# Moving the last chunk's group-0 normalisation from Pool to the vector engine, and issuing powers 4 to 7 together on Pool

A Trainium2 kernel in raw Bass, reviewed for correctness before it was run.

## The reference

~~~python
import numpy as np
import jax
import jax.numpy as jnp
def _softmax(x, axis=-1):
    return jax.nn.softmax(x, axis=axis)
def _gelu(x):
    return jax.nn.gelu(x, approximate=True)
def _silu(x):
    return jax.nn.silu(x)
def _sigmoid(x):
    return jax.nn.sigmoid(x)
def _layernorm(x, axis=-1, eps=1e-05):
    m = jnp.mean(x, axis=axis, keepdims=True)
    v = jnp.var(x, axis=axis, keepdims=True)
    return (x - m) / jnp.sqrt(v + eps)
def _scatter_add(tgt, idx, src, axis=0):
    return tgt.at[idx].add(src)
def _segment_sum(src, seg, n):
    return jax.ops.segment_sum(src, seg, n)
kernel_name = 'mk_sandwich_d1_jaxref_r2_48c96b'
def setup_inputs(seed: int=0):
    np.random.seed(seed)
    _w = jnp.asarray
    def _L0_attn_setup():
        import jax, jax.numpy as jnp
        import numpy as np
        N = 64
        H = 512
        L = 1024
        BATCH = 8
        def _dplr_kernel(Bc, Cc, Pc, Qc, Lam, step, seq_len):
            z = jnp.exp(-2j * jnp.pi * jnp.arange(seq_len) / seq_len).astype(jnp.complex64)
            g = 2.0 / step * (1.0 - z) / (1.0 + z)
            cden = 1.0 / (g[:, None] - Lam[None, :])
            k00 = jnp.einsum('hn,ln->hl', Cc * Bc, cden)
            k01 = jnp.einsum('hn,ln->hl', Cc * Pc, cden)
            k10 = jnp.einsum('n,ln->l', Qc * Bc, cden)
            k11 = jnp.einsum('n,ln->l', Qc * Pc, cden)
            at_roots = 2.0 / (1.0 + z) * (k00 - k01 * (k10 / (1.0 + k11)))
            return jnp.fft.ifft(at_roots, axis=-1).real
        key = jax.random.key(seed)
        ks = jax.random.split(key, 12)
        s = 1.0 / np.sqrt(N)
        n = jnp.arange(N, dtype=jnp.float32)
        return {'r': jax.random.normal(ks[0], (BATCH, L, H), dtype=jnp.float32), 'B_re': jax.random.normal(ks[1], (N,), dtype=jnp.float32) * s, 'B_im': jax.random.normal(ks[2], (N,), dtype=jnp.float32) * s, 'C_re': jax.random.normal(ks[3], (H, N), dtype=jnp.float32) * s, 'C_im': jax.random.normal(ks[4], (H, N), dtype=jnp.float32) * s, 'P_re': jax.random.normal(ks[5], (N,), dtype=jnp.float32) * s, 'P_im': jax.random.normal(ks[6], (N,), dtype=jnp.float32) * s, 'Q_re': jax.random.normal(ks[7], (N,), dtype=jnp.float32) * s, 'Q_im': jax.random.normal(ks[8], (N,), dtype=jnp.float32) * s, 'diag_re': -0.5 * jnp.ones((N,), dtype=jnp.float32), 'diag_im': jnp.pi * (n - N / 2.0), 'step': jnp.array([0.001], dtype=jnp.float32), 'D': jnp.zeros((1,), dtype=jnp.float32)}
    _L0_attn_in = _L0_attn_setup()
    def _L0_ffn_setup():
        import jax, jax.numpy as jnp
        import numpy as np
        from jax import lax
        T, B, I, M, O = (128, 64, 512, 512, 512)
        def _xavier(key, shape):
            fan_out, fan_in = shape
            limit = float(np.sqrt(6.0 / (fan_in + fan_out)))
            return jax.random.uniform(key, shape, jnp.float32, -limit, limit)
        key = jax.random.key(seed)
        ks = jax.random.split(key, 9)
        x = jax.random.normal(ks[0], (T, B, I), jnp.float32)
        return {'x': x, 'wf': _xavier(ks[1], (M, I)), 'uf': _xavier(ks[2], (M, M)), 'bf': jnp.zeros((M,), jnp.float32), 'wi': _xavier(ks[3], (M, I)), 'ui': _xavier(ks[4], (M, M)), 'bi': jnp.zeros((M,), jnp.float32), 'wc': _xavier(ks[5], (M, I)), 'uc': _xavier(ks[6], (M, M)), 'bc': jnp.zeros((M,), jnp.float32), 'wo': _xavier(ks[7], (O, I)), 'uo': _xavier(ks[8], (O, M)), 'bo': jnp.zeros((O,), jnp.float32), 'in_c': jnp.zeros((M,), jnp.float32)}
    _L0_ffn_in = _L0_ffn_setup()
    _d = {'L0_attn_r': _L0_attn_in['r'], 'L0_attn_B_re': _L0_attn_in['B_re'], 'L0_attn_B_im': _L0_attn_in['B_im'], 'L0_attn_C_re': _L0_attn_in['C_re'], 'L0_attn_C_im': _L0_attn_in['C_im'], 'L0_attn_P_re': _L0_attn_in['P_re'], 'L0_attn_P_im': _L0_attn_in['P_im'], 'L0_attn_Q_re': _L0_attn_in['Q_re'], 'L0_attn_Q_im': _L0_attn_in['Q_im'], 'L0_attn_diag_re': _L0_attn_in['diag_re'], 'L0_attn_diag_im': _L0_attn_in['diag_im'], 'L0_attn_step': _L0_attn_in['step'], 'L0_attn_D': _L0_attn_in['D'], 'L0_ffn_wf': _L0_ffn_in['wf'], 'L0_ffn_uf': _L0_ffn_in['uf'], 'L0_ffn_bf': _L0_ffn_in['bf'], 'L0_ffn_wi': _L0_ffn_in['wi'], 'L0_ffn_ui': _L0_ffn_in['ui'], 'L0_ffn_bi': _L0_ffn_in['bi'], 'L0_ffn_wc': _L0_ffn_in['wc'], 'L0_ffn_uc': _L0_ffn_in['uc'], 'L0_ffn_bc': _L0_ffn_in['bc'], 'L0_ffn_wo': _L0_ffn_in['wo'], 'L0_ffn_uo': _L0_ffn_in['uo'], 'L0_ffn_bo': _L0_ffn_in['bo'], 'L0_ffn_in_c': _L0_ffn_in['in_c']}
    _x0 = _d['L0_attn_r']
    _d['L0_attn_r'] = jax.random.normal(jax.random.fold_in(jax.random.key(seed), 1), (8, 2048, 512), dtype=_x0.dtype)
    del _x0
    return _d
def reference(L0_attn_r, L0_attn_B_re, L0_attn_B_im, L0_attn_C_re, L0_attn_C_im, L0_attn_P_re, L0_attn_P_im, L0_attn_Q_re, L0_attn_Q_im, L0_attn_diag_re, L0_attn_diag_im, L0_attn_step, L0_attn_D, L0_ffn_wf, L0_ffn_uf, L0_ffn_bf, L0_ffn_wi, L0_ffn_ui, L0_ffn_bi, L0_ffn_wc, L0_ffn_uc, L0_ffn_bc, L0_ffn_wo, L0_ffn_uo, L0_ffn_bo, L0_ffn_in_c):
    def _L0_attn_ref(r, B_re, B_im, C_re, C_im, P_re, P_im, Q_re, Q_im, diag_re, diag_im, step, D):
        import jax, jax.numpy as jnp
        import numpy as np
        N = 64
        H = 512
        L = 1024
        BATCH = 8
        def _dplr_kernel(Bc, Cc, Pc, Qc, Lam, step, seq_len):
            z = jnp.exp(-2j * jnp.pi * jnp.arange(seq_len) / seq_len).astype(jnp.complex64)
            g = 2.0 / step * (1.0 - z) / (1.0 + z)
            cden = 1.0 / (g[:, None] - Lam[None, :])
            k00 = jnp.einsum('hn,ln->hl', Cc * Bc, cden)
            k01 = jnp.einsum('hn,ln->hl', Cc * Pc, cden)
            k10 = jnp.einsum('n,ln->l', Qc * Bc, cden)
            k11 = jnp.einsum('n,ln->l', Qc * Pc, cden)
            at_roots = 2.0 / (1.0 + z) * (k00 - k01 * (k10 / (1.0 + k11)))
            return jnp.fft.ifft(at_roots, axis=-1).real
        step_c = jnp.maximum(step[0], 1e-06)
        Bc = B_re + 1j * B_im
        Cc = C_re + 1j * C_im
        Pc = P_re + 1j * P_im
        Qc = Q_re + 1j * Q_im
        Lam = diag_re + 1j * diag_im
        seq_len = r.shape[1]
        K = _dplr_kernel(Bc, Cc, Pc, Qc, Lam, step_c, seq_len)
        nfft = 2 * seq_len
        Kf = jnp.fft.rfft(K, n=nfft, axis=-1)
        uf = jnp.fft.rfft(r, n=nfft, axis=1)
        h1 = jnp.fft.irfft(uf * Kf.T[None], n=nfft, axis=1)[:, :seq_len]
        y1 = h1 + D[0] * r
        return jax.nn.gelu(y1, approximate=False)
    def _L0_ffn_ref(x, wf, uf, bf, wi, ui, bi, wc, uc, bc, wo, uo, bo, in_c):
        import jax, jax.numpy as jnp
        import numpy as np
        from jax import lax
        T, B, I, M, O = (128, 64, 512, 512, 512)
        def _xavier(key, shape):
            fan_out, fan_in = shape
            limit = float(np.sqrt(6.0 / (fan_in + fan_out)))
            return jax.random.uniform(key, shape, jnp.float32, -limit, limit)
        batch = x.shape[1]
        c0 = jnp.broadcast_to(in_c, (batch, in_c.shape[0]))
        def step(c, xt):
            ft = jax.nn.sigmoid(xt @ wf.T + c @ uf.T + bf)
            it = jax.nn.sigmoid(xt @ wi.T + c @ ui.T + bi)
            gt = jnp.tanh(xt @ wc.T + c @ uc.T + bc)
            c = ft * c + it * gt
            return (c, None)
        c_final, _ = lax.scan(step, c0, x)
        h = jnp.tanh(jnp.einsum('tbi,oi->tbo', x, wo) + c_final @ uo.T + bo)
        return h
    x = L0_attn_r
    x = x + _layernorm(_L0_attn_ref(_layernorm(x, axis=-1), L0_attn_B_re, L0_attn_B_im, L0_attn_C_re, L0_attn_C_im, L0_attn_P_re, L0_attn_P_im, L0_attn_Q_re, L0_attn_Q_im, L0_attn_diag_re, L0_attn_diag_im, L0_attn_step, L0_attn_D), axis=-1)
    x = x + _layernorm(_L0_ffn_ref(_layernorm(x, axis=-1), L0_ffn_wf, L0_ffn_uf, L0_ffn_bf, L0_ffn_wi, L0_ffn_ui, L0_ffn_bi, L0_ffn_wc, L0_ffn_uc, L0_ffn_bc, L0_ffn_wo, L0_ffn_uo, L0_ffn_bo, L0_ffn_in_c), axis=-1)
    return x
_drawn_inputs = setup_inputs
def setup_inputs(seed=0):
    import zlib
    import numpy as np
    out = dict(_drawn_inputs(seed))
    spreads = {'L0_attn_diag_re': (-0.5, 0.2),
     'L0_ffn_bf': (0.0, 0.664),
     'L0_ffn_bi': (0.0, 0.591),
     'L0_ffn_bc': (0.0, 0.1),
     'L0_ffn_bo': (0.0, 0.1),
     'L0_ffn_in_c': (0.0, 0.8)}
    factors = {'L0_attn_P_re': 3.212, 'L0_attn_P_im': 3.288, 'L0_attn_Q_re': 3.388, 'L0_attn_Q_im': 3.861}
    for name, (base, spread) in spreads.items():
        noise = np.random.default_rng([zlib.crc32(name.encode()), seed]).standard_normal(out[name].shape)
        drawn = base * np.exp(spread * noise) if base else spread * noise
        out[name] = jnp.asarray(drawn.astype(out[name].dtype))
    for name, factor in factors.items():
        out[name] = (out[name] * factor).astype(out[name].dtype)
    return out
~~~

## The kernel before

This version passed the check below.

Parts that the change does not touch are left out, as marked.

~~~python
import numpy as np
import concourse.bass as bass
from concourse import mybir
from contextlib import ExitStack
F32 = mybir.dt.float32
F16 = mybir.dt.float16
I32 = mybir.dt.int32
ALU = mybir.AluOpType
ACT = mybir.ActivationFunctionType
AX = mybir.AxisListType
MUL, ADD, SUB, MAX = ALU.mult, ALU.add, ALU.subtract, ALU.max
L, B, H, N = 2048, 8, 512, 64
NK = 16
G = 32
NG = H // G
EPS = 1e-5
WORDS = 53204
BACK = 2.0 ** -6
SM_PB = 0
SM_STEP = SM_PB + 8 * 65
SM_D = SM_STEP + 1
SM_BIAS = SM_D + 1
SM_INC = SM_BIAS + 12
SM_BO = SM_INC + 4
SM_COS = SM_BO + 512
SM_SIN = SM_COS + 16
SM_ID = SM_SIN + 16
SM_DM = SM_ID + 128
SM_ONE = SM_DM + 64
SM_MH = SM_ONE + 128
SM_END = SM_MH + 1
KERNEL = {n: i + 1 for i, n in enumerate("ksum inv0 e0t inv1 V Gp kv kdg kdg2".split())}
KERNEL.update({n: i + 1 for i, n in enumerate("id64 dr2 di2 OE0 OE1 V2 Gs".split())})
PARTS = [(0, 0), (0, 1), (1, 0)]
# ... lines 35 to 52 left out
TODO = {2: "inverse0", 3: "square0", 4: "square1", 5: "square2", 6: "square3", 7: "square4", 8: "square5", 9: "square6", 10: "square7", 11: "parts"}
PIECES_0 = [(-1, 0, G)] + [(k, 0, G) for k in range(5)] + [(5, 0, 16), (5, 16, 32)] + [(6, 8 * i, 8 * i + 8) for i in range(4)]
PIECES = PIECES_0[:6] + [(5, a, b) for a, b in ((0, 12), (12, 24), (24, 32))] + [(6, a, b) for a, b in ((0, 6), (6, 12), (12, 17), (17, 22), (22, 27), (27, 32))]
NP = len(PIECES)
CONVS = [2] * 16
CONV_AT = [range(sum(CONVS[:j]), sum(CONVS[:j + 1])) for j in range(16)]
NORM_FIRST = [0, 4, 1, 5, 2, 6, 7]
EARLY = {10: (0, 1, 2), 11: (3, 4), 12: (5, 6, 7), 13: (8, 9), 14: (10, 11), 15: (12, 13)}
EARLY_ACT = {11: (0, 1, 2, 3, 4), 12: (5, 6, 7), 13: (8, 9), 14: (10, 11), 15: (12, 13)}
# ... lines 62 to 106 left out
WEIGHTS_AT = weight_places()
# ... lines 108 to 112 left out
NU = 32
GROUPS = 6 * NU
PAIRS = 64
POOL_PAIRS = PAIRS - 3
TOTAL = GROUPS + PAIRS
PROD = {1: (0, 0, 0, 0), 2: (1, 0, 2, 1), 3: (2, 3, 2, 6), 4: (6, 1, 2, 2), 5: (3, 2, 0, 3), 6: (4, 2, 2, 4), 7: (5, 3, 0, 5)}
CHUNKS = (0, 2, 1, 3)
ORDER = [(b, j) for b in range(7) for j in (0, 1)] + [(7, 0), (0, 2), (7, 1), (0, 3)] + [(b, j) for b in range(1, 8) for j in (2, 3)]
# ... lines 121 to 127 left out
JORDER = (2, 3, 0, 1)
BORDER = (7, 0, 1, 2, 3, 4, 5, 6)
LAST_AT = tuple(GROUPS + 16 * i - 2 for i in range(4))
# ... lines 131 to 134 left out
LOADED = [U for U in range(NU) if U % 8 or U >= 16]
def state_parts(u):
    return 6 * (u + 1) - 3 * (sum(unit(v)[0] == 7 for v in range(u + 1)))
STEADY = {
# ... lines 139 to 141 left out
SPECIAL = {
# ... lines 143 to 161 left out
POOL_SUMS = (1, 2, 16, 17, 18, 19)
# ... lines 163 to 172 left out
DVE_AT, ACT_AT = prep_schedule("dve"), prep_schedule("act")
NZ, NRB, NXR = 5, 6, 4
def s4_lstm_program(nc, x, xr, xg, wts, cst, small, four, out):
    ctx = ExitStack()
    with ctx:
        big = ctx.enter_context(nc.sbuf_tensor("big", [128, WORDS], F32))
        bank = [ctx.enter_context(nc.psum_tensor(f"bank{i}", [128, 512], F32)) for i in range(8)]
        kpad = nc.dram_tensor("kpad", (H, 256), F32, kind="Internal")
        yd = nc.dram_tensor("yd", (NG, 128, B, NK, G), F32, kind="Internal").ap()
        wg = nc.dram_tensor("wg", (7, 128, 2, 7, 512), F16, kind="Internal").ap()
        wd = nc.dram_tensor("wd", (128, 2, 4, 512), F16, kind="Internal").ap()
        accd = nc.dram_tensor("accd", (3, 128, 512), F32, kind="Internal").ap()
        xtd = nc.dram_tensor("xtd", (NU - 2, 128, 4, 2, 4, 256), F16, kind="Internal").ap()
        x1d = nc.dram_tensor("x1d", (NU, 2, 128, 2, 512), F32, kind="Internal").ap()
        cfd = nc.dram_tensor("cfd", (2, 128, 4096), F16, kind="Internal").ap()
        names = ("sm cst four kp xt0 xt1 xt2 u00 u01 u02 u03 u10 u11 u12 u13 u20 u21 u22 u23 T0 T1 T2 y0 y1 w wd wu "
                 "pl dv ac pk ak_ it2 den1 den2 dr di E sig1 sig2 sig3 sig4 E0 neg ET CF fac e0 sq sqo as_ ak kw "
                 "KL kd kmax kmx Gm C16 gs kparts kscl C16h "
                 "rows aggr sqs var eps mv "
                 "sub nrm subc nrmc stin st sthi stlo om omhi omlo cv gl "
                 "w_max w_m w_t w_scl w_sum w_hi w_lo acc accs "
                 "wx wc "
# ... lines 195 to 198 left out
        s = {n: ctx.enter_context(nc.semaphore(f"s_{n}")) for n in names}
        for i in range(NXR):
            s[f"xr{i}"] = ctx.enter_context(nc.semaphore(f"s_xr{i}"))
        for i in range(NRB):
            s[f"rb{i}"] = ctx.enter_context(nc.semaphore(f"s_rb{i}"))
# ... lines 204 to 209 left out
        def bc(ap, n):
            return ap.unsqueeze(2).to_broadcast([128, ap.shape[1], n])
        def bm(ap, n):
            return ap.unsqueeze(1).to_broadcast([128, n, ap.shape[1]])
        sm = take(SM_END)
        invS = take(4)
# ... lines 216 to 222 left out
        Gm = take(128)
        mv = take(256).rearrange("p (t s) -> p t s", s=2)
        scale = take(16)
        M, T, u, X = [None] * 2, [None] * 3, [None] * 3, [None] * 2
# ... lines 227 to 249 left out
        Y = [take(4096).rearrange("p (b k h) -> p b k h", b=8, k=16) for _ in range(2)]
# ... lines 251 to 274 left out
        EL = take(2048).rearrange("p (k n) -> p k n", k=16)
        KL = take(2048).rearrange("p (k n) -> p k n", k=16)
        ET = KL
# ... lines 278 to 283 left out
        CF = take(4)
        hc = take(6)
        Er2 = take(256).rearrange("p (a n) -> p a n", a=2)
        EE = [take(256).rearrange("p (a n) -> p a n", a=2) for _ in range(2)]
        LT = take(512).rearrange("p (a n) -> p a n", a=4)
        OE = take(512).rearrange("p (a f s) -> p a f s", a=2, f=2)
        V = take(128)
# ... lines 291 to 297 left out
        PB = sm[:, SM_PB:SM_PB + 520].rearrange("p (r n) -> p r n", r=8)
# ... lines 299 to 314 left out
        E0 = EE[0][:, 0, :]
        mvk = mv.rearrange("p (k b) s -> p k b s", b=8)
        xv = xr
        FOUR = [(o_, f) for o_ in range(2) for f in range(2)]
        bS, bM, bC = bank[0:2], bank[2:4], bank[4:7]
        NC = len(bC)
# ... lines 321 to 330 left out
        WX, WC = [quarters(a) for a in wx_at], [quarters(a) for a in wc_at]
# ... lines 332 to 336 left out
        cf = [f32(a, 2048).rearrange("p (q a t) -> p q a t", q=4, a=2) for a in (t0_at + 4096, t1_at)]
        cc = [f16(y0_at + 3584 * i, 3584).rearrange("p (q l a t) -> p q l a t", q=7, l=2, a=2) for i in range(2)]
        Sc = [f32(a, 512).rearrange("p (a t) -> p a t", a=2) for a in (t2_at + 5376, win_at + 3584)]
        zt = [f32(a, 1024).rearrange("p (q t) -> p q t", q=4) for a in (x1_at, x1_at + 1024, y0_at + 7168)]
        x0 = [f32(x0_at + 512 * c, 512) for c in range(4)]
        xs0 = [f32(keep + 512 * r, 512) for r in range(3)] + [acc]
        fbs = f32(x0_at + 2048, 1536).rearrange("p (g h) -> p g h", g=3)
        Uo = f16(m0_at, 2048).rearrange("p (l k o) -> p l k o", l=2, k=4)
        Wq = [quarters(t0_at + 4096 + 1792 * l) for l in range(2)]
        xu_at = [u1_at, u1_at + 3584, t2_at, t0_at]
        xu0 = [f16(a, 1024).rearrange("p (l k t) -> p l k t", l=2, k=4) for a in xu_at]
        xu23 = [f16(a + 1024, 2048).rearrange("p (q l k t) -> p q l k t", q=2, l=2, k=4) for a in xu_at]
        xu1 = [f16(a + 3072, 512).rearrange("p (l k t) -> p l k t", l=2, k=2) for a in xu_at]
        rb_at = [x0_at + 2048, t2_at + 3584, keep, win_at, win_at + 1792, x1_at + 6144]
        rb = [f32(a, 1024).rearrange("p (r o) -> p r o", r=2) for a in rb_at]
        zh = zt + [f32(t1_at + 1024 * i, 1024).rearrange("p (q t) -> p q t", q=4) for i in range(2)]
        hst = f32(win_at + 1024, 64).rearrange("p (n r s) -> p n r s", n=4, r=2)
        cu_at = [[m0_at + 2048 + 256 * i for i in range(8)] + [x0_at + 1536],
                 [a + 256 * i for a in (keep + 1024, x0_at + 3072, t2_at + 4608) for i in range(3)]]
        def cu_block(i, q, p):
            return cu_at[i % 2][(0, 2, 5, 7)[q] + p]
        def cu_zero(i):
            return cu_at[i % 2][4]
        def two(a, b):
            return big[:, a:a + 2 * (b - a)].rearrange("p (q t) -> p q t", q=2)[:, :, 0:256]
        inv = [invS[:, g:g + 1] for g in range(4)]
        bias = sm[:, SM_BIAS:SM_BIAS + 12].rearrange("p (g m) -> p g m", g=3)
        in_c = sm[:, SM_INC:SM_INC + 4]
        bo = sm[:, SM_BO:SM_BO + 512]
        def bank_a(n):
            return bank[2 * (place(n) % 4)]
        def bank_b(n):
            return bank[2 * (place(n) % 4) + 1]
        def last_bank(i, r, p):
            return bank[2 * ((place(LAST_AT[i]) - 2 + p) % 4) + r]
        def item(e):
            if e < 8:
                e = (0, 1, 4, 5, 2, 3, 6, 7)[e]
            return e // 8, e % 8 // 4, e % 4
        def rows_y(v):
            return y1t if v == 1 else yt
        def first_sums(ss, p):
            (a0, a1), (b0, b1) = ([x0[c][:, 256 * r:256 * r + 256] for r in range(2)] for c in (p, p + 2))
            s1, s2, s3, s4 = (xs0[2 * p + r // 2][:, 256 * (r % 2):256 * (r % 2) + 256] for r in range(4))
            ss().tensor_tensor(s1, b0, b1, ADD).then_inc(s["ss"], 1)
            ss().tensor_tensor(s2, s1, a0, SUB).then_inc(s["ss"], 1)
            ss().tensor_tensor(s3, a0, b0, SUB).then_inc(s["ss"], 1)
            ss().tensor_tensor(s4, a1, s2, SUB).then_inc(s["ss"], 1)
        def rows_sums(w, ss, v, p):
            def half(c, r):
                return rows_y(v)[:, 8 * r:8 * r + 8, c, :]
            def out(c, r):
                return xb[c][:, 256 * r:256 * r + 256].rearrange("p (g h) -> p g h", g=8)
            w.wait_ge(s["x2"], 4 * v + 2 * p + 2)
            w.wait_ge(s[f"xl{p}"], 32 * v + 32)
            w.wait_ge(s[f"xl{p + 2}"], 32 * v + 32)
            ss.last, ss.count["ss"] = "ss", 8 * v + 4 * p
            ss().tensor_tensor(out(p, 0), half(p + 2, 0), half(p + 2, 1), ADD).then_inc(s["ss"], 1)
            ss().tensor_tensor(out(p, 1), out(p, 0), half(p, 0), SUB).then_inc(s["ss"], 1)
            ss().tensor_tensor(out(p + 2, 0), half(p, 0), half(p + 2, 0), SUB).then_inc(s["ss"], 1)
            ss().tensor_tensor(out(p + 2, 1), half(p, 1), out(p, 1), SUB).then_inc(s["ss"], 1)
        def source(e):
            v, p, k = item(e)
            if v == 0:
                return x0[p + 2 * k] if k < 2 else xs0[2 * p + k - 2]
            return rows_y(v)[:, :, p + 2 * k, :] if k < 2 else xb[p + 2 * (k - 2)].rearrange("p (g h) -> p g h", g=NG)
        def sync_program(e):
            w = Engine(e)
            def load_x(k):
                if k >= 3:
                    w.wait_ge(s["rows"], k - 2)
                    w.wait_ge(s["sqs"], k - 2)
                e.dma_start(xt[k % 3], xv[k]).then_inc(s[f"xt{k % 3}"], 16)
            def load_u(n):
                g, q = divmod(n, 4)
                if g >= NG:
                    return
                if g >= 3:
                    w.wait_ge(s["cv"], G * (g - 2))
                e.dma_start(u[g % 3][:, 4 * q:4 * q + 4], xg[g][:, 1024 * q:1024 * q + 1024].rearrange("s (k h b) -> s k h b", k=4, h=G)).then_inc(s[f"u{g % 3}{q}"], 16)
            def load_T(g, f):
                n = 2 * g + f
                w.wait_ge(s["kp"], 16)
# ... lines 420 to 455 left out
            w.wait_ge(s["ak"], 8)
            w.wait_ge(s["mv"], 16)
            for i in range(1, NG + 1):
                def weights(j):
# ... lines 460 to 680 left out
        def pool_program(e):
            w = Engine(e)
            c = Chain(w, s, "pl")
            def cmul(orr, oi, ar, ai, br_, bi_, w1, w2, name=None):
                c().tensor_tensor(w1, ar, br_, MUL).then_inc(s["pl"], 1)
                c().tensor_tensor(w2, ai, bi_, MUL).then_inc(s["pl"], 1)
                c().tensor_tensor(orr, w1, w2, SUB).then_inc(s["pl"], 1)
                c().tensor_tensor(w1, ar, bi_, MUL).then_inc(s["pl"], 1)
                c().tensor_tensor(w2, ai, br_, MUL).then_inc(s["pl"], 1)
# ... lines 690 to 727 left out
            scaled(t2, HQi, sg[5])
            both(Tr, t1, t2, SUB)
            scaled(t1, HQr, sg[5])
            scaled(t2, HQi, sg[4])
# ... lines 732 to 735 left out
            scaled(w2, row(Ti), col(HPi))
            both(w1, w2, w1, SUB)
            scaled(w2, dmod, sg[6])
            both(er, w1, w2, ADD)
# ... lines 740 to 742 left out
            scaled(w2, dmod, sg[7])
            both(ei, w2, w1, SUB)
            c().tensor_copy(E0[0:64, 0:64], er[0:64, :]).then_inc(s["pl"], 1)
            scaled(E0[0:64, 64:128], ei[0:64, :], -1.0)
# ... lines 747 to 750 left out
            for o_, (wr, wi) in enumerate(((Br, Bi), (Pr, Pi))):
                sgn = 1.0 - 2.0 * o_
                ha, hb, hn = (hc[:, 3 * o_ + r:3 * o_ + r + 1] for r in range(3))
                scaled(ha[0:64], col(wr)[0:64], sgn)
                scaled(ha[64:128], col(wi)[64:128], sgn)
                scaled(hb[0:64], col(wi)[0:64], sgn)
                scaled(hb[64:128], col(wr)[64:128], -sgn)
                scaled(hn, hb, -1.0)
                for f, (p_, q_) in enumerate(((ha, hb), (hn, ha))):
                    scaled(LT[:, 2 * o_ + f, 0:64], dmod, p_)
                    scaled(LT[:, 2 * o_ + f, 64:128], dmod, q_, "fac" if o_ and f else None)
            def power(k):
                w.wait_ge(s["as_"], k + 1)
                c().tensor_copy(Ak[:, k, 0, :], As[:, k, :]).then_inc(s["pl"], 1)
                both(Ak[:, k, 1, :], As[:, k, :], Ak[:, k, 0, :], SUB, "ak")
            def norm(n):
                g, q = divmod(n, 4)
                ug = u[g % 3][:, 4 * q:4 * q + 4]
                st = lambda r: mvk[:, 4 * q:4 * q + 4, :, r].unsqueeze(2).to_broadcast([128, 4, G, 8])
                p = norm_place(n)
                w.wait_ge(s[f"u{g % 3}{q}"], 16 * (g // 3 + 1))
                w.wait_ge(s["mv"], 4 * q + 4)
                e.tensor_tensor(ug, ug, st(0), SUB).then_inc(s["sub"], 1)
                w.wait_ge(s["sub"], p + 1)
                e.tensor_tensor(ug, ug, st(1), MUL).then_inc(s["nrm"], 1)
            def norm_chunk(k):
                ug = u[0][:, k]
                st = lambda r: mvk[:, k, :, r].unsqueeze(1).to_broadcast([128, G, 8])
                w.wait_ge(s["u03"], 16)
                w.wait_ge(s["mv"], k + 1)
                e.tensor_tensor(ug, ug, st(0), SUB).then_inc(s["subc"], 1)
                w.wait_ge(s["subc"], k - 11)
                e.tensor_tensor(ug, ug, st(1), MUL).then_inc(s["nrmc"], 1)
            for k in range(16):
                w.wait_ge(s["aggr"], k + 1)
                w.wait_ge(s["var"], k + 1)
                e.tensor_scalar(mvk[:, k, :, 1], mvk[:, k, :, 1], EPS, None, ADD).then_inc(s["eps"], 1)
                w.wait_ge(s["eps"], k + 1)
                e.tensor_tensor(mvk[:, k, :, 1], mvk[:, k, :, 1], mhalf.to_broadcast([128, 8]), ALU.pow).then_inc(s["mv"], 1)
                if k == 3:
                    power(0)
                    power(1)
                if k in (5, 6):
                    power(k - 3)
                if k in (7, 8):
                    power(2 * k - 10)
                    power(2 * k - 9)
                if k == 6:
                    w.wait_ge(s["KL"], 1)
                    c("kw").memset(Kw, 0.0).then_inc(s["kw"], 1)
                if k in (3, 5, 7, 9, 11):
                    norm(NORM_FIRST[(k - 3) // 2])
                if k >= 12:
                    norm_chunk(k)
            norm(6)
            norm(7)
            ws = Chain(w, s, "w_sum")
            def quarter_sums(n):
                m = 2 * (n // 4) + n % 2
                w.wait_ge(s["w"], 16 * (n + 1))
                w.wait_ge(s["w_hi"], high_base(m))
                w.wait_ge(s["w_lo"], low_base(m))
                for o, p0, p1 in ((Wt[0], W12, W11), (Wt[1], W22, Wt[0]), (W12, W22, W12), (Wt[2], W21, Wt[1])):
                    ws().tensor_tensor(o, p0, p1, SUB).then_inc(s["w_sum"], 1)
            for i in range(1, NG - 1):
                for q in range(4):
                    if i % 4 >= 2 and q == 0:
                        quarter_sums(i)
                    norm(4 * (i + 1) + q)
            rp = Chain(w, s, "rp")
            def rate(n, name):
                st = stt_[n % 4]
                w.wait_ge(s["ag" + name], n + 1)
                rp().tensor_scalar(st[:, 7:8], st[:, 7:8], EPS, None, ADD).then_inc(s["rp"], 1)
                rp().tensor_tensor(st[:, 7:8], st[:, 7:8], mhalf, ALU.pow).then_inc(s["rp"], 1)
                rp("r" + name).tensor_scalar(st[:, 6:7], st[:, 6:7], st[:, 7:8], -1.0, MUL, MUL).then_inc(s["r" + name], 1)
            def rates_together():
                mean, dev = stts[:, 1:4, 6], stts[:, 1:4, 7]
                w.wait_ge(s["ag1"], 4)
                rp().tensor_scalar(dev, dev, EPS, None, ADD).then_inc(s["rp"], 1)
                rp().tensor_tensor(dev, dev, mhalf.to_broadcast([128, 3]), ALU.pow).then_inc(s["rp"], 1)
                rp().tensor_tensor(mean, mean, dev, MUL).then_inc(s["rp"], 1)
                rp("r1").tensor_scalar(mean, mean, -1.0, None, MUL).then_inc(s["r1"], 3)
                rp.count["r1"] = 4
            rate(0, "1")
            rates_together()
            for n in range(4):
                rate(n, "2")
            w.wait_ge(s["x2"], 4)
            w.wait_ge(s["accs"], 16 * 3)
            ps = Chain(w, s, "ss")
            ps.last, ps.count["ss"] = "ss", 4
            first_sums(ps, 1)
            for v in range(1, NU):
# ... lines 845 to 853 left out
            def head_rates(m):
                st = hst[:, m % 4]
                var = st[:, :, 7]
                w.wait_ge(s["hag"], 2 * m + 2)
                rp().tensor_scalar(var, var, EPS, None, ADD).then_inc(s["rp"], 1)
                rp().tensor_tensor(var, var, mhalf.to_broadcast([128, 2]), ALU.pow).then_inc(s["rp"], 1)
                for r in range(2):
                    rp("rhm").tensor_scalar(st[:, r, 6:7], st[:, r, 6:7], st[:, r, 7:8], -1.0, MUL, MUL).then_inc(s["rhm"], 1)
            def head_sum(m):
                o = rb[m % NRB].rearrange("p r o -> p (r o)")
# ... lines 864 to 870 left out
        def act_program(e):
# ... lines 872 to 887 left out
            def mean(k, NB):
                i = k % 2
                c().activation(sums[:, i, 1, 0:8 - NB], sums[:, i, 0, 0:8 - NB], ACT.Copy, scale=-1.0 / H).then_inc(s["ac"], 1)
                c().activation(mvk[:, k, NB:8, 0], sums[:, i, 0, 0:8 - NB], ACT.Copy, scale=1.0 / H).then_inc(s["ac"], 1)
            def square_sum(k, b, NB):
                i = k % 2
# ... lines 894 to 896 left out
            def state(n):
                g, k = divmod(n, 15)
                Xg = X[g % 2].rearrange("p k l h b -> p k l (h b)")
                if k:
                    w.wait_ge(s["st"], 14 * g + k)
                else:
                    w.wait_ge(s["stin"], g + 1)
# ... lines 904 to 916 left out
            for k in range(16):
                NB = rows_of(k)
# ... lines 919 to 936 left out
                for b in range(NB, 8):
                    early()
                    square_sum(k, b, NB)
                c("var").activation(mvk[:, k, NB:8, 1], sums[:, k % 2, 2, 0:8 - NB], ACT.Copy, scale=1.0 / H).then_inc(s["var"], 1)
                if k == 10:
                    w.wait_ge(s["kscl"], 1)
# ... lines 943 to 955 left out
            w.wait_ge(s["rows"], 16)
            w.wait_ge(s["mv"], 16)
            w.wait_ge(s["ak"], 8)
            w.wait_ge(s["C16"], 1)
# ... lines 960 to 998 left out
            def by_rows(n, o, rows):
                st = stt_[n % 4]
                return e.activation(o, rows.rearrange("p (g h) -> p g h", g=NG) if len(rows.shape) == 2 else rows, ACT.Identity,
                                    bias=st[:, 6:7], scale=st[:, 7:8])
            def norm1(n):
                w.wait_ge(s["r1"], n + 1)
# ... lines 1005 to 1103 left out
            def head_norm(m):
                st = hst[:, m % 4]
                for r in range(2):
                    zr = zh[m % NZ][:, 2 * r:2 * r + 2]
                    w.wait_ge(s["rhm"], 2 * m + r + 1)
                    e.activation(zr, zr, ACT.Identity, bias=st[:, r, 6:7], scale=st[:, r, 7:8]).then_inc(s["hn"], 1)
            for n in range(TOTAL + 3):
                u, gi = divmod(n, 6)
# ... lines 1112 to 1162 left out
        def dve_program(e):
# ... lines 1164 to 1170 left out
            c().tensor_tensor(q2, bc(cosl, 64), bm(row(Li), 16), MUL).then_inc(s["dv"], 1)
            c("di").tensor_tensor(di, bc(s2, 64), q2, SUB).then_inc(s["di"], 1)
            w.wait_ge(s["den1"], 1)
            c("den2").reciprocal(den, den).then_inc(s["den2"], 1)
# ... lines 1175 to 1184 left out
            def sigma2():
                w.wait_ge(s["sig3"], 1)
                c("sig4").reciprocal(sg[2], sg[2]).then_inc(s["sig4"], 1)
            def power(k, E):
                w.wait_ge(s["ak_"], KERNEL["id64"])
                c("as_").scalar_tensor_tensor(As[:, k, :], E, 64.0, id64, MUL, ADD).then_inc(s["as_"], 1)
            def square_first():
                w.wait_ge(s["pk"], KERNEL["e0t"])
                w.wait_ge(s["E0"], 1)
                c("e0").tensor_copy(EE[0][:, 1, :], bank[4][:, 0:128]).then_inc(s["e0"], 1)
                power(0, EE[0][:, 0, :])
            def square(k):
                now, nxt = EE[k % 2], EE[(k + 1) % 2]
# ... lines 1198 to 1202 left out
                if k == 6:
                    power(7, EE[1][:, 1, :])
                else:
                    power(k + 1, nxt[:, 0, :])
            def kappa2():
                k10r, k10i, k11r, k11i, n1, n2, n3, n4, n5, kr, ki = (kap[:, r, :] for r in range(2, 13))
# ... lines 1209 to 1223 left out
                c().tensor_tensor(n3, k10r, k11i, MUL).then_inc(s["dv"], 1)
                c().tensor_tensor(n2, n2, n3, SUB).then_inc(s["dv"], 1)
                c().tensor_tensor(ki, n2, n1, MUL).then_inc(s["dv"], 1)
            def kappa_E(half):
                kr, ki = kap[:, 11, :], kap[:, 12, :]
                if half:
                    c().tensor_tensor(q1, bc(kr, 64), di, MUL).then_inc(s["dv"], 1)
                    c().tensor_tensor(q2, bc(ki, 64), dr, MUL).then_inc(s["dv"], 1)
                    c("KL").tensor_tensor(KL[:, :, 64:128], q1, q2, SUB).then_inc(s["KL"], 1)
                    return
                c().tensor_tensor(q1, bc(kr, 64), dr, MUL).then_inc(s["dv"], 1)
# ... lines 1235 to 1265 left out
            def kernel_parts():
# ... lines 1267 to 1269 left out
                w.wait_ge(s["C16h"], 1)
                c("C16").scalar_tensor_tensor(C16[:, 1, :], Cst, m, C16[:, 0, :], MUL, SUB).then_inc(s["C16"], 1)
            def state(n):
                g, k = divmod(n, 15)
                w.wait_ge(s["sthi"], n + 1)
                Xg = X[g % 2].rearrange("p k l h b -> p k l (h b)")
                e.scalar_tensor_tensor(Xg[:, k, 1], bS[n % 2][:, 0:256], BACK, Xg[:, k, 0], MUL, SUB).then_inc(s["stlo"], 1)
            def outm(g, i):
                k, h0, h1 = pieces(g)[i]
# ... lines 1279 to 1283 left out
                Mg = M[g % 2]
                e.scalar_tensor_tensor(Mg[:, 1, h0:h1, lo:lo + wide], o, BACK, Mg[:, 0, h0:h1, lo:lo + wide], MUL, SUB).then_inc(s["omlo"], 1)
            for k in range(16):
                NB = rows_of(k)
                i = k % 2
                steps = list(EARLY.get(k, ()))
                for b in range(NB):
                    w.wait_ge(s[f"xt{k % 3}"], 16 * (k // 3 + 1))
                    if k >= 2:
                        w.wait_ge(s["aggr"], k - 1)
                    ins = e.bn_stats(st6[:, i, b, :], xt[k % 3][:, b, :])
                    if b == NB - 1:
                        ins.then_inc(s["rows"], 1)
                    if steps and (b % 2 == 0 or b == NB - 1):
                        j = steps.pop(0)
                        state(j)
                        if j < len(PIECES_0):
                            outm(0, j)
                    if b == 2 and k in (7, 8, 9):
                        square(2 * k - 12)
                    if b == 2 and k == 9:
                        kernel_scales()
                w.wait_ge(s["rows"], k + 1)
                for b in range(NB):
                    ins = e.bn_aggr(mvk[:, k, b, :], st6[:, i, b, :])
                    if b == NB - 1:
                        ins.then_inc(s["aggr"], 1)
                if k == 0:
                    sigma()
                if k == 1:
                    sigma2()
                if k == 2:
                    kappa2()
                if k == 3:
                    kappa_E(0)
                    square_first()
                    kappa_E(1)
                    square(0)
                if k == 6:
                    square(1)
                if k == 7:
                    kernel_out()
                    square(3)
                if k == 8:
                    kernel_max()
                    square(5)
                if k == 9:
                    kernel_parts()
            state(14)
            w.wait_ge(s["sqs"], 16)
            w.wait_ge(s["ak"], 8)
            w.wait_ge(s["mv"], 16)
            w.wait_ge(s["kp"], 16)
            wm = Chain(w, s, "w_m")
            wa = Chain(w, s, "acc")
            for i in range(1, NG + 1):
                for j in range(16):
                    if i < NG and j < 15:
                        state(15 * i + j)
                    if i < NG and j < NP:
                        outm(i, j)
                    for step, n, f in WEIGHTS_AT[i, j]:
                        g = n // 4
                        m = 2 * g + n % 2
                        part = slice(512 * f, 512 * f + 512)
                        if step == "most":
                            w.wait_ge(s["w"], 16 * (n + 1))
                            at = 2 + 4 * (n % 4) + f
                            wm("w_max").tensor_reduce(mx[:, at:at + 1], win[:, part], AX.X, MAX, apply_absolute_value=True).then_inc(s["w_max"], 1)
                        if step == "most2":
                            wm().tensor_reduce(mx[:, 0:1], mx[:, 2:10], AX.X, MAX).then_inc(s["w_m"], 1)
                        if step == "most3":
                            w.wait_ge(s["w_t"], 2 * g + 1)
                            wm().tensor_reduce(mx[0:1, 10:11], wbank[0:1, 0:128], AX.X, MAX).then_inc(s["w_m"], 1)
                            wm().tensor_scalar(mx[0:1, 10:11], mx[0:1, 10:11], 1e-30, None, MAX).then_inc(s["w_m"], 1)
                        if step == "most4":
                            w.wait_ge(s["w_t"], 2 * g + 2)
                            S = scl[:, 0, g:g + 1]
                            wm().tensor_copy(S, wbank[:, 0:1]).then_inc(s["w_m"], 1)
                            wm().tensor_scalar(S.bitcast(I32), S.bitcast(I32), 0x7F800000, None, ALU.bitwise_and).then_inc(s["w_m"], 1)
                            wm().tensor_scalar(invS[:, g:g + 1], S, 2.0 ** -12, None, MUL).then_inc(s["w_m"], 1)
                            wm("w_scl").reciprocal(scl[:, 1, g:g + 1], invS[:, g:g + 1]).then_inc(s["w_scl"], 1)
                        if step == "start":
                            w.wait_ge(s["w"], 16 * (n + 1))
                            w.wait_ge(s["accs"], 16 * g)
                            if f == 0:
                                wa().tensor_scalar(acc, winv[:, f, :], in_c[:, f:f + 1], None, MUL).then_inc(s["acc"], 1)
                            else:
                                wa().scalar_tensor_tensor(acc, winv[:, f, :], in_c[:, f:f + 1], acc, MUL, ADD).then_inc(s["acc"], 1)
                        if step == "lo":
                            w.wait_ge(s["w_hi"], high_base(m) + (f + 1) * (2 if m < 7 else 1))
                            w.wait_ge(s["w_scl"], g + 1)
                            if m == 7:
                                e.scalar_tensor_tensor(wout[:, 1, part], win[:, part], scl[:, 1, g:g + 1], wout[:, 0, part], MUL, SUB).then_inc(s["w_lo"], 1)
                            else:
                                if f >= 3:
                                    w.wait_ge(s["w_sum"], 4 * m + f - 2)
                                e.scalar_tensor_tensor(cut_quarter(f, 1), wsrc[f], scl[:, 1, g:g + 1], wbank.rearrange("p (k o) -> p k o", k=2), MUL, SUB).then_inc(s["w_lo"], 1)
            pr = Chain(w, s, "pr")
            w.wait_ge(s["gl"], 8 * (NG - 1))
# ... lines 1384 to 1391 left out
            def stat(n):
                v, c, st = n // 4, CHUNKS[n % 4], stt_[n % 4]
                if n < 4:
                    w.wait_ge(s["yc"], 2)
                    pr().bn_stats(st0[n][:, 6:12], yt[:, NG - 1, c, :]).then_inc(s["pr"], 1)
                    pr("ag1").bn_aggr(st[:, 6:8], st0[n]).then_inc(s["ag1"], 1)
                    return
                w.wait_ge(s["yl"], 16 * (v + 1))
                if n >= 4:
                    w.wait_ge(s["x2"], n - 3)
                pr().bn_stats(st[:, 0:6], rows_y(v)[:, :, c, :]).then_inc(s["pr"], 1)
                pr("ag1").bn_aggr(st[:, 6:8], st[:, 0:6]).then_inc(s["ag1"], 1)
            def add(n):
                v, c, st = n // 4, CHUNKS[n % 4], stt_[n % 4]
                xc = xb[c].rearrange("p (g h) -> p g h", g=NG)
                w.wait_ge(s["yu"], n + 1)
                w.wait_ge(s[f"xl{c}"], 32 * v + 16)
                pr("x1").tensor_tensor(xc, xc, rows_y(v)[:, :, c, :], ADD).then_inc(s["x1"], 1)
                pr().bn_stats(st[:, 0:6], xb[c]).then_inc(s["pr"], 1)
                pr("ag2").bn_aggr(st[:, 6:8], st[:, 0:6]).then_inc(s["ag2"], 1)
            ss = Chain(w, s, "ss")
            def low(i):
                v, p, k = item(i)
                w.wait_ge(s["xh"], i + 1)
                if v == 0:
                    hi, lo = (slot[0][:, k, l, :, 128 * p:128 * p + 128] for l in range(2))
                    e.tensor_tensor(lo, bank[2 + i % 6][:, :].rearrange("p (k t) -> p k t", k=4), hi, SUB).then_inc(s["xlo"], 1)
                    return
                w.wait_ge(s[f"xq{k}"], 16 * (2 * v - 2 + p))
                if k >= 2:
                    w.wait_ge(s["ss"], 8 * v + 4 * p + 4)
                hi, lo = (xs16[k][:, l, :].rearrange("p (g h) -> p g h", g=NG) for l in range(2))
                e.tensor_tensor(lo, source(i), hi, SUB).then_inc(s["xlo"], 1)
            def prepare(step, v):
                n, i = 4 * v, 8 * v
# ... lines 1427 to 1436 left out
            def split(u, q, src, r):
                c16 = cc[unit(u)[1] % 2]
                base = state_parts(u - 1) if u else 0
                w.wait_ge(s["chi"], base + r + 1)
                e.tensor_tensor(c16[:, q, 1], src, c16[:, q, 0], SUB).then_inc(s["clo"], 1)
            def state_sums(u, place):
                c32, last = cf[unit(u)[1] % 2], unit(u)[0] == 7
                base = state_parts(u - 1) if u else 0
                if place == 0:
# ... lines 1446 to 1454 left out
                    cs().tensor_tensor(Sc[0], c32[:, 2], c32[:, 3], ADD).then_inc(s["cs"], 1)
                    cs().tensor_tensor(Sc[1], Sc[0], c32[:, 0], SUB).then_inc(s["cs"], 1)
                    split(u, slice(0, 2), c32[:, 0:2], 0)
                if place == 1 and not last:
# ... lines 1459 to 1461 left out
                    w.wait_ge(s["clo"], base + 4)
                    cs().tensor_tensor(Sc[0], c32[:, 0], c32[:, 2], SUB).then_inc(s["cs"], 1)
                    cs().tensor_tensor(Sc[1], c32[:, 1], Sc[1], SUB).then_inc(s["cs"], 1)
                if place == 2 and not last:
                    w.wait_ge(s["cs"], 4 * (u + 1 - sum(unit(v)[0] == 7 for v in range(u))))
# ... lines 1467 to 1530 left out
            def head_stat(m, r):
                st = hst[:, m % 4, r]
                w.wait_ge(s["th"], m + 1 + (r if m == PAIRS - 1 else 0))
                if m >= 4:
                    w.wait_ge(s["hn"], 2 * m - 6)
                hv().bn_stats(st[:, 0:6], zh[m % NZ][:, 2 * r:2 * r + 2].rearrange("p q t -> p (q t)")).then_inc(s["pr"], 1)
                hv("hag").bn_aggr(st[:, 6:8], st[:, 0:6]).then_inc(s["hag"], 1)
            def head_state(i):
                if i < 2:
# ... lines 1540 to 1552 left out
            for n in range(TOTAL + 3):
# ... lines 1554 to 1584 left out
                if 1 <= n <= TOTAL:
                    w.wait_ge(s["p7"], n)
                    w.wait_ge(s["k5"], n)
                    e.tensor_tensor(z[:, 2:4, :], bank_a(n - 1)[:, 0:256].unsqueeze(1).to_broadcast([128, 2, 256]), z[:, 2:4, :], ADD).then_inc(s["u2"], 1)
                if m == PAIRS:
                    head_stat(m - 2, 0)
# ... lines 1591 to 1607 left out
        def pe_program(e):
# ... lines 1609 to 1658 left out
            def wait_u(n):
                if n == 3:
                    w.wait_ge(s["nrmc"], 4)
                else:
                    w.wait_ge(s["nrm"], norm_place(n) + 1)
            def state_in(n):
                g, k = divmod(n, 15)
                o = bS[n % 2][:, 0:256]
                if g == 0 and k >= 12:
                    w.wait_ge(s["nrmc"], k - 11)
                else:
                    wait_u(4 * g + k // 4)
# ... lines 1671 to 1689 left out
            def state_low(n):
# ... lines 1691 to 1693 left out
                if k:
                    w.wait_ge(s["stlo"], n)
                    e.matmul(o, Ak[:, 7, 0, :], Xg[:, k - 1, 1], start=False, stop=True).then_inc(s["st"], 1)
            def outm(g, i):
                k, h0, h1 = pieces(g)[i]
# ... lines 1699 to 1708 left out
                for a, (lw, lx) in enumerate(PARTS):
                    r = C16[:, lx, g * G:(g + 1) * G].unsqueeze(2) if k < 0 else Mg[:, lx, h0:h1, 0:wide]
                    ins = e.matmul(o, Ak[:, max(k, 0), lw, :], r, start=(a == 0), stop=(a == 2))
                    if a == 2:
# ... lines 1713 to 1916 left out
_WN = ["wf", "uf", "wi", "ui", "wc", "uc", "wo", "uo"]
def kernel(**inputs):
# ... lines 1919 to 1956 left out
    for name, arr in (("x", x), ("xr", xr), ("xg", xg), ("wts", wts), ("cst", cst), ("small", small), ("four", four)):
        arrays[name] = arr
        args.append(nc.dram_tensor(name, arr.shape, _mybir.dt.from_np(arr.dtype), kind="ExternalInput").ap())
    out = nc.dram_tensor("out", (B, L, H), F32, kind="ExternalOutput").ap()
# ... lines 1961 to 1964 left out
~~~

## The change

The change shortens the Pool tail at the end of the statistics loop. Chunk 15 of input group 0 is now normalised on the vector engine: the mean is subtracted as soon as its statistics are complete, then `state(14)` runs, then the row is scaled by the inverse deviation once Pool has raised it. Pool keeps chunks 12 to 14, and it now makes the four power splits 4 to 7 in one block at k = 7. The counters `subc` and `nrmc` keep their totals of four.

~~~diff
--- before.py
+++ after.py
@@ -374,8 +374,10 @@
                 e = (0, 1, 4, 5, 2, 3, 6, 7)[e]
             return e // 8, e % 8 // 4, e % 4
         def rows_y(v):
             return y1t if v == 1 else yt
+        def last_rows():
+            return u[0][:, 15], [mvk[:, 15, :, r].unsqueeze(1).to_broadcast([128, G, 8]) for r in range(2)]
         def first_sums(ss, p):
             (a0, a1), (b0, b1) = ([x0[c][:, 256 * r:256 * r + 256] for r in range(2)] for c in (p, p + 2))
             s1, s2, s3, s4 = (xs0[2 * p + r // 2][:, 256 * (r % 2):256 * (r % 2) + 256] for r in range(4))
             ss().tensor_tensor(s1, b0, b1, ADD).then_inc(s["ss"], 1)
@@ -791,17 +793,17 @@
                     power(0)
                     power(1)
                 if k in (5, 6):
                     power(k - 3)
-                if k in (7, 8):
-                    power(2 * k - 10)
-                    power(2 * k - 9)
+                if k == 7:
+                    for r in range(4, 8):
+                        power(r)
                 if k == 6:
                     w.wait_ge(s["KL"], 1)
                     c("kw").memset(Kw, 0.0).then_inc(s["kw"], 1)
                 if k in (3, 5, 7, 9, 11):
                     norm(NORM_FIRST[(k - 3) // 2])
-                if k >= 12:
+                if 12 <= k < 15:
                     norm_chunk(k)
             norm(6)
             norm(7)
             ws = Chain(w, s, "w_sum")
@@ -1328,9 +1330,18 @@
                     kernel_max()
                     square(5)
                 if k == 9:
                     kernel_parts()
+            uk, st = last_rows()
+            w.wait_ge(s["u03"], 16)
+            w.wait_ge(s["aggr"], 16)
+            w.wait_ge(s["var"], 16)
+            e.tensor_tensor(uk, uk, st[0], SUB).then_inc(s["subc"], 1)
             state(14)
+            w.wait_ge(s["mv"], 16)
+            w.wait_ge(s["subc"], 4)
+            w.wait_ge(s["nrmc"], 3)
+            e.tensor_tensor(uk, uk, st[1], MUL).then_inc(s["nrmc"], 1)
             w.wait_ge(s["sqs"], 16)
             w.wait_ge(s["ak"], 8)
             w.wait_ge(s["mv"], 16)
             w.wait_ge(s["kp"], 16)
~~~

## The check

The check is the build for the chip, then a run in the instruction-level simulator with its race detector on. The run must end, and the outputs must be finite and agree with the reference within bounds. The ways it can end:

A. it passes
B. a data race: two accesses to the same memory (SBUF, PSUM or DRAM) that nothing orders, a PSUM bank conflict among them
C. a semaphore race: a wait that different increments can meet, or an increment or clear that is not ordered with a wait and can change what the wait sees
D. deadlock or hang: instructions wait on each other for ever, whether the build finds the cycle, the simulator stops, or the run times out
E. NaN or inf turns up in an output or on the way
F. wrong values: finite, but they differ from the reference by more than the check allows
G. a read of memory that was never written or still holds another tile's data, or an access out of bounds
H. the build refuses the kernel: no space, an operand or instruction that the hardware rules do not allow, or a check of the builder such as low-precision accumulation
I. the chip stops the program with an error

## The review, before the run

**`subc`, the doubtful place.** Before, Pool made all four increments and waited after each: `w.wait_ge(s["subc"], k - 11)`, so 1, 2, 3, 4. Now Pool makes three (k = 12, 13, 14). The fourth comes from the vector engine: `e.tensor_tensor(uk, uk, st[0], SUB).then_inc(s["subc"], 1)`.

That instruction waits only on `u03` ≥ 16, `aggr` ≥ 16 and `var` ≥ 16. The question is what puts it after Pool's `subc` ≥ 3 wait in `norm_chunk(14)`.
- `aggr` is incremented by the vector engine itself, and `var` by ScalarE. Neither loop waits on Pool's chunk 14.
- `load_x(15)` waits only on `rows` and `sqs`.
- At k = 15 the vector engine runs `EARLY[15] = (12, 13)`. `state(13)` waits `sthi` ≥ 14, behind which PE's `state_in(13)` waits `nrmc` ≥ 2. This orders the new increment after Pool's waits for 1 and 2.
- Pool's third product is first required by `state_in(14)` (`nrmc` ≥ 3). It is consumed through `state(14)`, which comes after the new SUB.
- The explicit `w.wait_ge(s["nrmc"], 3)` also comes after it.

So with `subc` = 2 and Pool's chunk-14 SUB in flight, the vector increment can make it 3. Pool would then start its MUL on `u[0][:, 14]` before its own SUB has finished. In time, Pool probably finishes chunk 14 during the vector engine's k = 15 trip, so the values would likely be right. Nothing enforces that order. Only a PE order that runs `state_in(14)` before `state_low(13)` would close it. That sequence is in left-out lines and seems unlikely, since the bank `state_in(14)` uses must first be released by `state(12)`.

**`nrmc`.** PE waits for 1, 2, 3 and 4. The vector MUL increments only after `nrmc` ≥ 3, so the fourth count cannot stand in for a Pool one. Safe.

**`u[0][:, 15]`.** The load is covered by `u03` ≥ 16. The vector SUB precedes the MUL by `subc` ≥ 4, which needs all four increments. PE reads the quarter after `nrmc` ≥ 4 in `wait_u(3)`. The reload for group 3 waits `cv` ≥ 32. Safe.

**`mvk[:, 15]`.** Means come from `bn_aggr` (`aggr`) and from ScalarE, whose later `var` increment covers its chain. While the vector engine reads column 0, Pool may do EPS and `pow` on column 1, which are different words. The MUL reads column 1 after `mv` ≥ 16. Safe for a detector that is exact to the element. Interleaved `yt` chunks in `stat` and `norm1` already appear to need that.

**Powers.** Pool now blocks at k = 7 until `as_` = 8. That count is reached by `square(6)` on the vector engine at k = 9, b = 2. What is delayed is `norm(1)` and `mv` from 9 on. Chunk 4 is first needed for state 4 at k = 11, and the visible loops wait on `mv` only for Pool's own norms or after the loop. `Kw` is cleared at k = 6, before the block. The `ak` order and total of 8 are unchanged. No cycle found.

**Deadlock at the tail.** Pool's `mv` 16 needs `aggr` 16 and `var` 16, both raised before the vector engine waits on it. Pool's chunks 12 to 14 do not need chunk 15. No cycle.

**Shapes and numerics.** `uk` and both broadcasts are [128, 32, 8], and the operations are the same subtract and multiply. Partitions start at 0. Nothing new is uninitialised.

Least trust: the unguarded `subc` increment in the vector engine's SUB.

A 14%, B 5%, C 75%, D 3%, E 0.5%, F 1%, G 0.5%, H 0.5%, I 0.5%.

Forecast: C.

## The result

The version failed with a semaphore race.

~~~text
SemaphoreRace: DVE (I-9045) increments semaphore 171:s_subc from 3 to 4 and is not ordered after Pool (I-17576)'s wait for it >= 3, which can be met by Pool (I-17574) (incremented it to 3) and also by this update: on hardware the wait may pass after either.
~~~

## The repair

A later version passed the same check. Against the failing version:

~~~diff
--- before.py
+++ after.py
@@ -1328,24 +1328,24 @@
                     square(3)
                 if k == 8:
                     kernel_max()
                     square(5)
                 if k == 9:
                     kernel_parts()
             uk, st = last_rows()
             w.wait_ge(s["u03"], 16)
             w.wait_ge(s["aggr"], 16)
+            w.wait_ge(s["nrmc"], 3)
             w.wait_ge(s["var"], 16)
-            e.tensor_tensor(uk, uk, st[0], SUB).then_inc(s["subc"], 1)
+            e.tensor_tensor(uk, uk, st[0], SUB).then_inc(s["nrmc"], 1)
             state(14)
             w.wait_ge(s["mv"], 16)
-            w.wait_ge(s["subc"], 4)
-            w.wait_ge(s["nrmc"], 3)
+            w.wait_ge(s["nrmc"], 4)
             e.tensor_tensor(uk, uk, st[1], MUL).then_inc(s["nrmc"], 1)
             w.wait_ge(s["sqs"], 16)
             w.wait_ge(s["ak"], 8)
             w.wait_ge(s["mv"], 16)
             w.wait_ge(s["kp"], 16)
             wm = Chain(w, s, "w_m")
             wa = Chain(w, s, "acc")
             for i in range(1, NG + 1):
                 for j in range(16):
@@ -1663,19 +1663,19 @@
             def samples():
                 w.wait_ge(s["ak_"], KERNEL["V2"])
                 w.wait_ge(s["neg"], 1)
                 for m in range(4):
                     ins = e.matmul(bank[6][:, m * 128:(m + 1) * 128], Cst[:, m * 128:(m + 1) * 128], V, start=True, stop=True)
                     if m == 3:
                         ins.then_inc(s["pk"], 1)
             def wait_u(n):
                 if n == 3:
-                    w.wait_ge(s["nrmc"], 4)
+                    w.wait_ge(s["nrmc"], 5)
                 else:
                     w.wait_ge(s["nrm"], norm_place(n) + 1)
             def state_in(n):
                 g, k = divmod(n, 15)
                 o = bS[n % 2][:, 0:256]
                 if g == 0 and k >= 12:
                     w.wait_ge(s["nrmc"], k - 11)
                 else:
                     wait_u(4 * g + k // 4)
~~~

## Which parts matter

Each of these was run through the same check:

- only the part of the repair at lines 1337 to 1342 (from `w.wait_ge(s["var"], 16)`) of the failing version: failed with a data race ("RaceCondition: Single-core race (core 0) / WRITE(big) without proper synchronization with prior op READ(big) which is PE instruction #188, but this WRITE is only synchronized with PE instructions through #186. / Prior Instruction I-20834 :  PE Matmult wait:S[s_nrmc]>=4 out=[dt.float32@bank4_set:[[512, 128], [1, 128]]] in=[dt.float32@big_set+9488:[[53204, 128], [256, 16], [1, 8]], dt.float32@big_set+7440:[[53204, 128], [1, 128]]] start_tensor_calc=True stop_tensor_calc=False tile_size=(128, 128) tile_position=(0, 0) ")
- only the part of the repair at lines 1672 to 1672 (from `w.wait_ge(s["nrmc"], 4)`) of the failing version: failed with a semaphore race, as before

## Why

The fault is that the vector engine took over one of four increments on a counter that Pool still waits on count by count.

**Pool's side.** `norm_chunk` raises `subc` with its subtraction. It then waits `w.wait_ge(s["subc"], k - 11)` before the product. With `if 12 <= k < 15:` those waits are for 1, 2 and 3. At k = 14 the wait for 3 is meant to say that Pool's own subtraction on chunk 14 has landed.

**The vector engine's side.** After its loop it issues `e.tensor_tensor(uk, uk, st[0], SUB).then_inc(s["subc"], 1)`. The waits in front of it are `u03` 16, `aggr` 16 and `var` 16. None of them comes from Pool's work on chunk 14.

The nearest earlier link is `state(13)`, the last state in `EARLY[15]`. It waits `sthi` 14, behind which stands `state_in(13)` with `nrmc` ≥ 2. So the increment is ordered after Pool's waits for 1 and 2, but not after the wait for 3. `w.wait_ge(s["nrmc"], 3)` would supply that link, but it stands after the subtraction.

The bad order is therefore legal. `subc` is 2 and Pool's chunk-14 subtraction is still running. The vector subtraction finishes and makes it 3, and Pool's wait for 3 passes on the wrong increment.

In the simulated run Pool came first: the tool saw the vector engine go "from 3 to 4". It objects because "on hardware the wait may pass after either".

**The repair.** It does two things on the vector engine.
- It puts `w.wait_ge(s["nrmc"], 3)` before the subtraction. Pool's third `nrmc` increment comes from its chunk-14 product, which follows its `subc` wait for 3. The vector subtraction therefore starts after that wait has passed.
- It counts the subtraction on `nrmc` instead of `subc`. `subc` then has only Pool increments, three of them.

On `nrmc` the order is now 1, 2, 3 from Pool, then 4 from the vector subtraction, then 5 from the vector product, which waits for 4. The vector subtraction waits for 3 first, so it cannot stand in for a Pool count. This is a cure, because the increment that could meet the wait no longer exists on that counter.

The change in `wait_u(3)` from 4 to 5 belongs to the new count. The runs of parts show it:
- With only the vector-engine part, the run reported no semaphore race. It reported a data race with a PE matmul whose wait is `S[s_nrmc]>=4`. Count 4 was now the subtraction, so PE could read chunk 15 while the product still had to write it.
- With only the 5, the semaphore race stayed as before. That line does not touch `subc`. With four `nrmc` increments in all, a wait for 5 could also never be met, but the race was reported first.

**What is not settled.** The moved wait and the change of counter were not run apart. By the code, moving `w.wait_ge(s["nrmc"], 3)` before the subtraction and keeping `subc` and the PE wait of 4 should be enough (not run). Changing the counter without the moved wait would open the same kind of race on `nrmc` (not run). The regrouped powers 4 to 7 and the k < 15 bound are unchanged in the passing version, so neither had to be undone.

## On a chip

Harm is possible but not shown. By the code, if Pool lagged enough, its wait could pass early and its product on chunk 14 could start before its own subtraction was known complete. The Trainium skill's GPSIMD Engine Reference measures stale reads only where a different core wrote the partitions; these two in-place operations cover the same partitions, so whether values would go wrong is open.

## The review in hindsight

The review was right in letter and in place. The deciding step was listing what the vector engine waits on before its subtraction and finding the ordering reaches only `nrmc` ≥ 2, while "The explicit `w.wait_ge(s["nrmc"], 3)` also comes after it". The tool names the same pair, the increment from 3 to 4 and the wait for 3.

One step was weaker than it looks: "That sequence is in left-out lines and seems unlikely, since the bank `state_in(14)` uses must first be released by `state(12)`." That release does not place `state_in(14)` after `state_low(13)`. `state_low` waits `stlo` ≥ n, so `state_low(13)` also needs `state(12)` done, and either PE order would satisfy it. The conclusion held, but the tool settled it and the reason given did not.

## What to carry to other kernels

When one of several increments on a semaphore moves to another engine, keeping the total is not enough. For every wait on that semaphore that is meant to pass without the moved increment, show that the moved increment is ordered after the wait, or after all the increments that the wait counts. If the count is moved to another semaphore instead, recheck every wait on that one against the new numbering: here the PE waits for 1, 2 and 3 could stay, but the PE wait left at 4 turned the repair into a data race.
